# A change to a kernel

A Trainium2 kernel in Tile for eight cores. Each change is traced through the code before it is run; then its result is given, and at the end why.

## The inputs

From the reference program:

~~~python
kernel_name = 'mk_xattn_ffn_d1_seqx_r4_966a7a'
~~~

The reference program's inputs, by name, type and shape, before any split over the cores:

~~~text
x: bfloat16 [4, 512, 512]
ctx_512: bfloat16 [4, 512, 128]
L0_xattn_W: bfloat16 [1, 256]
L0_xattn_b: bfloat16 [1]
L0_ffn_gate_w: bfloat16 [16, 512]
L0_ffn_expert_gate_up: bfloat16 [16, 704, 512]
L0_ffn_expert_down: bfloat16 [16, 512, 352]
L0_ffn_shared_gate_up: bfloat16 [2816, 512]
L0_ffn_shared_down: bfloat16 [512, 1408]
L0_ffn_shared_gate_vec: bfloat16 [1, 512]
~~~

## The kernel

This version passes the check below.

~~~python
import numpy as np
import ml_dtypes
import concourse.bass as bass
from concourse import mybir
BF = mybir.dt.bfloat16
F32 = mybir.dt.float32
ALU = mybir.AluOpType
ACT = mybir.ActivationFunctionType
P = 128
H = 512
KT = 4
E = 16
I = 352
SI = 1408
C = 96
NT = 2
SHARD = ("core_a", "core_b", "hbm")
G8 = [list(range(8))]
def input_shard_spec():
    return {
        "x": (("core_a", "core_b"), "hbm", None),
        "ctx_512": (("core_a", "core_b"), None, None),
        "L0_ffn_expert_gate_up": (SHARD, None, None),
        "L0_ffn_expert_down": (SHARD, None, None),
    }
C1 = 64
C2 = 32
def _consts():
    p = np.arange(P)
    ident = np.eye(P)
    upper = (p[:, None] < p[None, :]).astype(np.float32)
    iota = np.broadcast_to(np.concatenate([np.arange(1, 65), -np.arange(33, 97)])[None, :], (P, P))
    sel = np.zeros((P, 4, P))
    for a in range(2):
        for m in range(P):
            r = m // 16
            sel[2 * r + a, a, m] = 1
            sel[16 + 2 * r + a, 2 + a, m] = 1
    cb = np.concatenate([upper, iota, sel.reshape(P, 4 * P)], axis=1)
    cf = np.zeros((P, 9), np.float32)
    for j in range(4):
        cf[:, j] = 16 * j + (p % 16) + 1
        cf[:, 4 + j] = -(16 * (j + 2) + (p % 16) + 1)
    cf[:, 8] = -0.5
    return ident.astype(ml_dtypes.bfloat16), cb.astype(ml_dtypes.bfloat16), cf
def kernel(tc, ins, outs):
    nc = tc.nc
    x, ctx = ins["x"], ins["ctx_512"]
    W, b = ins["L0_xattn_W"], ins["L0_xattn_b"]
    gate_w, egu, edn = ins["L0_ffn_gate_w"], ins["L0_ffn_expert_gate_up"], ins["L0_ffn_expert_down"]
    sgu, sdn, svec = ins["L0_ffn_shared_gate_up"], ins["L0_ffn_shared_down"], ins["L0_ffn_shared_gate_vec"]
    id_np, cb_np, cf_np = _consts()
    id_d = nc.inline_tensor(id_np, name="ident")
    cb_d = nc.inline_tensor(cb_np, name="cbf")
    cf_d = nc.inline_tensor(cf_np, name="cf32")
    with (
        tc.sbuf_pool(name="one", bufs=1) as one,
        tc.sbuf_pool(name="wk", bufs=3) as wk,
        tc.psum_pool(name="ps", bufs=1) as ps,
    ):
        def psum(tag, bufs, dtype=F32):
            return ps.tile([P, 512 if dtype == F32 else 1024], dtype, tag=tag, bufs=bufs, name=tag)
        def gu(dtype=F32):
            return psum("gu", 4, dtype)
        def dn(dtype=F32):
            return psum("dn", 2, dtype)
        x_t = [one.tile([P, H], BF, name=f"x{t}") for t in range(NT)]
        cx = one.tile([P, 4, P], BF, name="cx")
        cxo = one.tile([P, 2, P], BF, name="cxo")
        ident = one.tile([P, P], BF, name="ident")
        cb = one.tile([P, cb_np.shape[1]], BF, name="cb")
        cf = one.tile([P, 9], F32, name="cf")
        wij = one.tile([P, 2], BF, name="wij")
        bt = one.tile([P, 1], BF, name="bt")
        gw = one.tile([E + 1, H], BF, name="gw")
        zero = one.tile([P, 512], BF, name="zero")
        nc.vector.memset(zero[:], 0.0)
        nc.scalar.dma_start(out=cx[:], in_=ctx[0].rearrange("(n p) d -> p n d", p=P))
        nc.sync.dma_start(out=ident[:], in_=id_d[:, :])
        nc.scalar.dma_start(out=gw[:E], in_=gate_w[:, :])
        nc.sync.dma_start(out=x_t[0][:], in_=x[0, 0:P, :])
        nc.scalar.dma_start(out=gw[E:E + 1], in_=svec[:, :])
        nc.sync.dma_start(out=x_t[1][:], in_=x[0, P:2 * P, :])
        with nc.allow_non_contiguous_dma(reason="tiny column loads"):
            nc.gpsimd.dma_start(out=wij[:], in_=W[0].rearrange("(n p) -> p n", p=P))
            nc.gpsimd.dma_start(out=bt[:], in_=b[:].unsqueeze(0).to_broadcast([P, 1]))
        nc.gpsimd.dma_start(out=cf[:], in_=cf_d[:, :])
        pid = nc.sync.partition_id()
        half = pid % 2
        nc.sync.dma_start(
            out=cxo[:], in_=ctx[0, bass.ds(half * 256, 256), :].rearrange("(n p) d -> p n d", p=P)
        )
        nc.gpsimd.dma_start(out=cb[:], in_=cb_d[:, :])
        upper = cb[:, 0:128]
        iota = cb[:, 128:256]
        sel = cb[:, 256:768].rearrange("p (n m) -> p n m", n=4)
        ones = one.tile([P, P], BF, name="ones")
        nc.gpsimd.memset(ones[:], 1.0)
        id32 = one.tile([P, P], F32, name="id32")
        nc.gpsimd.tensor_copy(out=id32[:], in_=ident[:])
        def warm(n):
            for _ in range(n):
                d = gu()
                nc.tensor.matmul(d[:], lhsT=zero[:, :P], rhs=zero[:], start=True, stop=True)
        warm(7)
        sguT = one.tile([P, KT, 2 * SI], BF, name="sguT")
        sdnT = one.tile([P, SI // P, H], BF, name="sdnT")
        for lo, hi in ((0, 256), (256, 768), (768, 1408)):
            for o in (0, SI):
                nc.sync.dma_start_transpose(out=sguT[:, :, o + lo:o + hi], in_=sgu[o + lo:o + hi, :])
        eguT = [one.tile([P, KT, 2 * I], BF, name=f"eguT{a}") for a in range(2)]
        ednT = [one.tile([P, 3, H], BF, name=f"ednT{a}") for a in range(2)]
        nc.sync.dma_start_transpose(out=sdnT[:], in_=sdn[:, :])
        for a in range(2):
            nc.sync.dma_start_transpose(out=eguT[a][:], in_=egu[a])
        edn_r = [one.tile([P, 4, I], BF, name=f"ednr{a}") for a in range(2)]
        for a in range(2):
            nc.sync.dma_start(out=edn_r[a][:], in_=edn[a].rearrange("(n p) i -> p n i", p=P))
        def stats(src, eps, nm):
            st = wk.tile([P, 6], F32, name=nm + "st")
            nc.vector.bn_stats(out=st[:], in_=src)
            mv = one.tile([P, 2], F32, name=nm + "mv")
            nc.vector.bn_aggr(out=mv[:], in_=st[:])
            ve = wk.tile([P, 1], F32, name=nm + "ve")
            nc.vector.tensor_scalar(out=ve[:], in0=mv[:, 1:2], scalar1=eps, scalar2=None, op0=ALU.add)
            rstd = one.tile([P, 1], F32, name=nm + "rs")
            nc.gpsimd.tensor_tensor(out=rstd[:], in0=ve[:], in1=cf[:, 8:9], op=ALU.pow)
            return mv, rstd
        m1 = [stats(x_t[t][:], 1e-5, f"a{t}") for t in range(NT)]
        cxT = one.tile([P, 4, P], BF, name="cxT")
        cxoT = one.tile([P, 2, P], BF, name="cxoT")
        wjb = one.tile([P, P], BF, name="wjb")
        nc.gpsimd.tensor_copy(out=wjb[:], in_=wij[:, 1:2].to_broadcast([P, P]))
        hb = one.tile([P, 1], F32, name="hb")
        nc.gpsimd.tensor_scalar(out=hb[:], in0=bt[:], scalar1=0.5, scalar2=None, op0=ALU.mult)
        tp = gu(BF)
        for n in range(4):
            nc.tensor.transpose(tp[:, n * P:(n + 1) * P], cx[:, n, :], ident[:])
        nc.vector.tensor_copy(out=cxT[:], in_=tp[:, :512].rearrange("p (n m) -> p n m", n=4))
        sj = psum("sc", 2)
        nc.tensor.matmul(sj[:], lhsT=wjb[:], rhs=cxT[:].rearrange("p n m -> p (n m)"), start=True, stop=True)
        tp = gu(BF)
        for n in range(2):
            nc.tensor.transpose(tp[:, n * P:(n + 1) * P], cxo[:, n, :], ident[:])
        nc.scalar.copy(out=cxoT[:], in_=tp[:, :256].rearrange("p (n m) -> p n m", n=2))
        sip = dn()
        sib = one.tile([P, NT], F32, name="sib")
        for t in range(NT):
            nc.tensor.matmul(sip[:, t:t + 1], lhsT=cxoT[:, t, :], rhs=wij[:, 0:1], start=True, stop=True)
        nc.scalar.activation(out=sib[:], in_=sip[:, 0:NT], func=ACT.Identity, bias=hb[:], scale=0.5)
        z, th = [], []
        for t in range(NT):
            h_ = wk.tile([P, H], F32, name="th", bufs=2)
            nc.scalar.activation(out=h_[:], in_=sj[:], func=ACT.Tanh, bias=sib[:, t:t + 1], scale=0.5)
            th.append(h_)
        sas = []
        for t in range(NT):
            sa = wk.tile([P, 1], F32, name="sa")
            nc.vector.tensor_scalar(
                out=sa[:], in0=m1[t][1][:], scalar1=0.4 / 0.3, scalar2=1.0 / 0.3, op0=ALU.mult, op1=ALU.add
            )
            sas.append(sa)
        gwT = one.tile([P, KT, E + 1], BF, name="gwT")
        gwc = one.tile([P, KT, E + 1], F32, name="gwc")
        tp = gu(BF)
        for k in range(KT):
            nc.tensor.transpose(tp[:, k * 32:k * 32 + E + 1], gw[:, k * P:(k + 1) * P], ident[:E + 1, :E + 1])
        nc.vector.tensor_copy(out=gwT[:], in_=tp[:, :128].rearrange("p (k e) -> p k e", k=KT)[:, :, :E + 1])
        gs = dn()
        for k in range(KT):
            nc.tensor.matmul(gs[:, :E + 1], lhsT=ones[:], rhs=gwT[:, k, :], start=(k == 0), stop=(k == KT - 1))
        nc.vector.scalar_tensor_tensor(
            out=gwc[:], in0=gs[:, :E + 1].unsqueeze(1).to_broadcast([P, KT, E + 1]), scalar=-1.0 / H,
            in1=gwT[:], op0=ALU.mult, op1=ALU.add,
        )
        warm(3)
        for t in range(NT):
            zt = one.tile([P, H], F32, name=f"z{t}")
            nc.vector.scalar_tensor_tensor(
                out=zt[:], in0=x_t[t][:], scalar=sas[t][:], in1=th[t][:], op0=ALU.mult, op1=ALU.add
            )
            z.append(zt)
        mask = [one.tile([P, E], BF, name=f"mask{t}") for t in range(NT)]
        pw = [one.tile([P, 2 * E], BF, name=f"pw{t}") for t in range(NT)]
        gat = [one.tile([P, E, C1], BF, name=f"gat{t}") for t in range(NT)]
        ls_, mx_, m2 = [], [], []
        for t in range(NT):
            m2.append(stats(z[t][:], 1e-5 / 0.09, f"b{t}"))
        for t in range(NT):
            tp = gu()
            for k in range(KT):
                nc.tensor.transpose(tp[:, k * P:(k + 1) * P], z[t][:, k * P:(k + 1) * P], id32[:])
            zT = wk.tile([P, KT, P], F32, name="zT", bufs=2)
            nc.scalar.copy(out=zT[:], in_=tp[:].rearrange("p (k m) -> p k m", k=KT))
            lg = dn()
            for k in range(KT):
                nc.tensor.matmul(
                    lg[:, :E + 1], lhsT=zT[:, k, :], rhs=gwc[:, k, :], start=(k == 0), stop=(k == KT - 1)
                )
            ls = wk.tile([P, E + 1], F32, name="ls")
            nc.vector.tensor_copy(out=ls[:], in_=lg[:, :E + 1])
            mx = wk.tile([P, 8], F32, name="mx")
            nc.vector.max(out=mx[:], in_=ls[:, :E])
            nc.vector.tensor_scalar(out=mask[t][:], in0=ls[:, :E], scalar1=mx[:, 3:4], scalar2=None, op0=ALU.is_ge)
            pp = dn()
            nc.tensor.matmul(pp[:, :E], lhsT=upper, rhs=mask[t][:], start=True, stop=True)
            nc.vector.scalar_tensor_tensor(
                out=pw[t][:, 0:E], in0=pp[:, :E], scalar=float(-C if t else 1), in1=mask[t][:], op0=ALU.add, op1=ALU.mult
            )
            ls_.append(ls)
            mx_.append(mx)
            for q in range(2):
                nc.vector.tensor_tensor(
                    out=gat[t][:, 8 * q:8 * q + 8, :],
                    in0=iota[:, t * C1:(t + 1) * C1].unsqueeze(1).to_broadcast([P, 8, C1]),
                    in1=pw[t][:, 8 * q:8 * q + 8].unsqueeze(2).to_broadcast([P, 8, C1]), op=ALU.is_equal,
                )
        hh, hT = [], one.tile([P, KT, NT * P], BF, name="hT")
        for t in range(NT):
            mv, rstd = m2[t]
            nb = wk.tile([P, 1], F32, name="nb")
            nc.vector.tensor_scalar(out=nb[:], in0=mv[:, 0:1], scalar1=rstd[:], scalar2=-1.0, op0=ALU.mult, op1=ALU.mult)
            h_ = one.tile([P, H], BF, name=f"hh{t}")
            nc.scalar.activation(out=h_[:], in_=z[t][:], func=ACT.Identity, bias=nb[:], scale=rstd[:])
            hh.append(h_)
            tp = gu(BF)
            for k in range(KT):
                nc.tensor.transpose(tp[:, k * P:(k + 1) * P], h_[:, k * P:(k + 1) * P], ident[:])
            cp = nc.scalar.copy if t else nc.vector.tensor_copy
            cp(out=hT[:, :, t * P:(t + 1) * P], in_=tp[:, :512].rearrange("p (k m) -> p k m", k=KT))
        gsig = one.tile([P, NT], F32, name="gsig")
        x1 = []
        for t in range(NT):
            mv, rstd = m2[t]
            nm = wk.tile([P, 1], F32, name="nm")
            nc.vector.tensor_scalar(out=nm[:], in0=mx_[t][:, 0:1], scalar1=rstd[:], scalar2=-1.0, op0=ALU.mult, op1=ALU.mult)
            ex = wk.tile([P, E], F32, name="ex")
            nc.scalar.activation(out=ex[:], in_=ls_[t][:, :E], func=ACT.Exp, bias=nm[:], scale=rstd[:])
            sg = wk.tile([P, 1], F32, name="sg")
            hr = wk.tile([P, 1], F32, name="hr")
            nc.vector.tensor_scalar(out=hr[:], in0=rstd[:], scalar1=0.5, scalar2=None, op0=ALU.mult)
            nc.scalar.activation(out=sg[:], in_=ls_[t][:, E:E + 1], func=ACT.Tanh, scale=hr[:])
            nc.vector.tensor_scalar(out=gsig[:, t:t + 1], in0=sg[:], scalar1=0.5, scalar2=0.5, op0=ALU.mult, op1=ALU.add)
            em = wk.tile([P, E], F32, name="em")
            es = wk.tile([P, 1], F32, name="es")
            nc.vector.scalar_tensor_tensor(
                out=em[:], in0=ex[:], scalar=1.0, in1=mask[t][:], op0=ALU.mult, op1=ALU.mult, accum_out=es[:]
            )
            rs = wk.tile([P, 1], F32, name="rs")
            nc.vector.reciprocal(out=rs[:], in_=es[:])
            nc.vector.tensor_scalar(out=pw[t][:, E:2 * E], in0=em[:], scalar1=rs[:], scalar2=None, op0=ALU.mult)
            sb_ = wk.tile([P, 1], F32, name="sb")
            nc.vector.tensor_scalar(
                out=sb_[:], in0=m1[t][0][:, 0:1], scalar1=m1[t][1][:], scalar2=-0.4, op0=ALU.mult, op1=ALU.mult
            )
            nc.vector.tensor_scalar(out=sb_[:], in0=sb_[:], scalar1=0.3, scalar2=None, op0=ALU.add)
            x1t = one.tile([P, H], F32, name=f"x1{t}")
            nc.gpsimd.tensor_scalar(out=x1t[:], in0=z[t][:], scalar1=0.3, scalar2=sb_[:], op0=ALU.mult, op1=ALU.add)
            x1.append(x1t)
        send1 = one.tile([P, 8, KT, 2 * C1], BF, name="send1")
        send2 = one.tile([P, 8, KT, 2 * C2], BF, name="send2")
        recv1 = one.tile([P, 8, KT, 2, C1], BF, name="recv1")
        recv2 = one.tile([P, 8, KT, 2, C2], BF, name="recv2")
        for q in range(2):
            for k in range(KT):
                pt = psum("sc", 2)
                nc.tensor.matmul(
                    pt[:], lhsT=hh[0][:, k * P:(k + 1) * P],
                    rhs=gat[0][:, 8 * q:8 * q + 8, :].rearrange("p e c -> p (e c)"), start=True, stop=False,
                )
                nc.tensor.matmul(
                    pt[:].rearrange("p (e c) -> p e c", e=8)[:, :, C2:C1], lhsT=hh[1][:, k * P:(k + 1) * P],
                    rhs=gat[1][:, 8 * q:8 * q + 8, 0:C2], start=False, stop=True,
                )
                cp = nc.vector.tensor_copy if k % 2 else nc.scalar.copy
                cp(out=send1[:, 4 * q:4 * q + 4, k, :], in_=pt[:].rearrange("p (s f) -> p s f", s=4))
        for k in range(KT):
            pt = psum("sc", 2)
            nc.tensor.matmul(
                pt[:], lhsT=hh[1][:, k * P:(k + 1) * P], rhs=gat[1][:, :, C2:C1], start=True, stop=True,
            )
            cp = nc.vector.tensor_copy if k % 2 else nc.scalar.copy
            cp(out=send2[:, :, k, :], in_=pt[:].rearrange("p (s f) -> p s f", s=8))
        pwT = one.tile([2 * E, NT * P], BF, name="pwT")
        tp = dn(BF)
        for t in range(NT):
            nc.tensor.transpose(tp[:2 * E, t * P:(t + 1) * P], pw[t][:], ident[:])
        nc.scalar.copy(out=pwT[:], in_=tp[:2 * E, :NT * P])
        sct = []
        for a in range(2):
            pb = dn()
            nc.tensor.matmul(pb[:, :256], lhsT=sel[:2 * E, a, :], rhs=pwT[:], start=True, stop=True)
            nc.tensor.matmul(pb[:, 256:512], lhsT=sel[:2 * E, 2 + a, :], rhs=pwT[:], start=True, stop=True)
            pbs = one.tile([P, 512], BF, name=f"pbs{a}")
            nc.scalar.copy(out=pbs[:], in_=pb[:])
            s = one.tile([P, NT, 4, P], BF, name=f"sct{a}")
            for t in range(NT):
                for j in range(4):
                    nc.vector.scalar_tensor_tensor(
                        out=s[:, t, j], in0=pbs[:, t * P:(t + 1) * P], scalar=cf[:, 4 * t + j:4 * t + j + 1],
                        in1=pbs[:, 256 + t * P:256 + (t + 1) * P], op0=ALU.is_equal, op1=ALU.mult,
                    )
            sct.append(s)
        shm = one.tile([P, SI // P, 256], BF, name="shm")
        for i in range(SI // P):
            pg, pu = gu(), gu()
            for ptile, off in ((pg, 0), (pu, SI)):
                for k in range(KT):
                    nc.tensor.matmul(
                        ptile[:, :256], lhsT=sguT[:, k, off + i * P:off + (i + 1) * P], rhs=hT[:, k, :],
                        start=(k == 0), stop=(k == KT - 1),
                    )
            sg = wk.tile([P, 256], BF, name="sgs")
            nc.scalar.activation(out=sg[:], in_=pg[:, :256], func=ACT.Silu)
            nc.vector.tensor_tensor(out=shm[:, i, :], in0=pu[:, :256], in1=sg[:], op=ALU.mult)
        def shared_down(t):
            pd = dn()
            for i in range(SI // P):
                nc.tensor.matmul(
                    pd[:], lhsT=shm[:, i, t * P:(t + 1) * P], rhs=sdnT[:, i, :],
                    start=(i == 0), stop=(i == SI // P - 1),
                )
            nc.vector.scalar_tensor_tensor(
                out=x1[t][:], in0=pd[:], scalar=gsig[:, t:t + 1], in1=x1[t][:], op0=ALU.mult, op1=ALU.add
            )
        shared_down(0)
        for a in range(2):
            for i in range(3):
                w = 96 if i == 2 else P
                tp = dn(BF)
                for m in range(4):
                    nc.tensor.transpose(tp[:w, m * P:(m + 1) * P], edn_r[a][:, m, i * P:i * P + w], ident[:])
                cp = nc.vector.tensor_copy if i % 2 else nc.scalar.copy
                cp(out=ednT[a][:w, i, :], in_=tp[:w, :512])
        yR = [[one.tile([P, nj * H], BF, name=f"yR{p}{a}") for a in range(2)] for p, nj in enumerate((4, 2))]
        allo = [one.tile([P, 8, H], BF, name="allo0"), one.tile([P, 2, 8, 256], BF, name="allo1")]
        fin = [one.tile([P, H], BF, name=f"fin{t}") for t in range(NT)]
        o = outs[0][:, :, :].flatten_outer_dims().rearrange("(r t p) f -> t p r f", r=8, t=NT)
        with tc.collective(
            replica_groups=G8,
            shared_outs=[recv1[:], recv2[:], *(yR[p][a][:] for p in range(2) for a in range(2)), allo[0][:], allo[1][:]],
            sems=9,
        ) as cc:
            sem = list(cc.sems)
            for s_, (src, dst) in enumerate(((send1, recv1), (send2, recv2))):
                inc = cc.remote_dma_broadcast_einops(
                    dst[:].rearrange("p r k a c -> p r (k a c)"), src[:].rearrange("p s k f -> p s (k f)"),
                    remote_sem=sem[s_], rearrange="R p S f -> S p R f",
                )
                cc.wait_inc(sem[s_], inc, acquire=[dst[:]])
            for p, (rv, cw, nj) in enumerate(((recv1, C1, 4), (recv2, C2, 2))):
                ncol = 8 * cw
                for a in range(2):
                    hm = one.tile([P, 3, 4, 8, 16], BF, name=f"hm{p}{a}", tag=f"hm{a}")
                    y = one.tile([P, nj * H], BF, name=f"y{p}{a}", tag=f"y{a}", padded_shape=[P, 4 * H])
                    for i in range(3):
                        w = 96 if i == 2 else P
                        pg, pu = gu(), gu()
                        for u, ptile in enumerate((pg, pu)):
                            for k in range(KT):
                                c0 = u * I + i * P
                                nc.tensor.matmul(
                                    ptile[:w, :ncol], lhsT=eguT[a][:, k, c0:c0 + w], rhs=rv[:, :, k, a, :],
                                    start=(k == 0), stop=(k == KT - 1),
                                )
                        sg = wk.tile([P, ncol], BF, name=f"sge{p}")
                        nc.scalar.activation(out=sg[:w], in_=pg[:w, :ncol], func=ACT.Silu)
                        nc.vector.tensor_tensor(
                            out=hm[:w, i, :nj].rearrange("p j s c -> p s j c"),
                            in0=pu[:w, :ncol].rearrange("p (s j c) -> p s j c", s=8, j=nj),
                            in1=sg[:w].rearrange("p (s j c) -> p s j c", s=8, j=nj), op=ALU.mult,
                        )
                    for j in range(nj):
                        pd = dn()
                        for i in range(3):
                            w = 96 if i == 2 else P
                            nc.tensor.matmul(
                                pd[:], lhsT=hm[:w, i, j].rearrange("p s c -> p (s c)"), rhs=ednT[a][:w, i, :],
                                start=(i == 0), stop=(i == 2),
                            )
                        cp = nc.vector.tensor_copy if j % 2 else nc.scalar.copy
                        cp(out=y[:, j * H:(j + 1) * H], in_=pd[:])
                    s_ = 2 + 2 * p + a
                    inc = cc.remote_dma_broadcast_einops(
                        yR[p][a][:], y[:], remote_sem=sem[s_], rearrange="R (S c) f -> S (R c) f",
                    )
                    cc.wait_inc(sem[s_], inc, acquire=[yR[p][a][:]])
                if p == 0:
                    pc = psum("sc", 2)
                    for a in range(2):
                        for j in range(4):
                            nc.tensor.matmul(
                                pc[:], lhsT=sct[a][:, 0, j], rhs=yR[0][a][:, j * H:(j + 1) * H],
                                start=(a == 0 and j == 0), stop=(a == 1 and j == 3),
                            )
                    nc.vector.tensor_tensor(out=fin[0][:], in0=pc[:], in1=x1[0][:], op=ALU.add)
                    inc = cc.remote_dma_broadcast_einops(
                        allo[0][:], fin[0][:], remote_sem=sem[6], repeat="R p f -> S p R f",
                    )
                    cc.wait_inc(sem[6], inc, acquire=[allo[0][:]])
                    nc.sync.dma_start(out=o[0], in_=allo[0][:])
                    pch = [psum("sc", 2) for _ in range(2)]
                if p == 1:
                    shared_down(1)
                for h in range(2):
                    c = slice(h * 256, (h + 1) * 256)
                    for a in range(2):
                        for j in range(2):
                            src = yR[p][a]
                            j0 = j + 2 * (1 - p)
                            nc.tensor.matmul(
                                pch[h][:, :256], lhsT=sct[a][:, 1, 2 * p + j],
                                rhs=src[:, j0 * H + h * 256:j0 * H + (h + 1) * 256],
                                start=(p == 0 and a == 0 and j == 0), stop=(p == 1 and a == 1 and j == 1),
                            )
                    if p == 0:
                        continue
                    nc.vector.tensor_tensor(out=fin[1][:, c], in0=pch[h][:, :256], in1=x1[1][:, c], op=ALU.add)
                    inc = cc.remote_dma_broadcast_einops(
                        allo[1][:, h], fin[1][:, c], remote_sem=sem[7 + h], repeat="R p f -> S p R f",
                    )
                    cc.wait_inc(sem[7 + h], inc, acquire=[allo[1][:, h]])
                    nc.sync.dma_start(out=o[1, :, 0:4, c], in_=allo[1][:, h, 0:4])
                    nc.scalar.dma_start(out=o[1, :, 4:8, c], in_=allo[1][:, h, 4:8])
~~~

## The check

Each version is built for the chip and then run in the instruction-level simulator with its race detector on. The run must end, and the outputs must be finite and agree with the reference within bounds. A version can fail by a data race, a semaphore race, a deadlock, NaN or inf, wrong values, a read of memory that it has not written, or a refusal by the build. The simulator fills memory that was never written with NaN and refuses most reads of bytes that still belong to an earlier tile. Tile gives a tile its slot at its first write; tiles of one tag take their slots in the order in which the code first writes them, while other ready work may be reordered; a deadlock over slots is found when the kernel is built.

## Change 1, to the kernel above

~~~diff
--- before.py
+++ after.py
@@ -36,22 +36,24 @@
             r = m // 16
             sel[2 * r + a, a, m] = 1
             sel[16 + 2 * r + a, 2 + a, m] = 1
-    cb = np.concatenate([upper, iota, sel.reshape(P, 4 * P)], axis=1)
+    cb = np.concatenate([upper, iota], axis=1)
     cf = np.zeros((P, 9), np.float32)
     for j in range(4):
         cf[:, j] = 16 * j + (p % 16) + 1
         cf[:, 4 + j] = -(16 * (j + 2) + (p % 16) + 1)
     cf[:, 8] = -0.5
-    return ident.astype(ml_dtypes.bfloat16), cb.astype(ml_dtypes.bfloat16), cf
+    bf = ml_dtypes.bfloat16
+    return ident.astype(bf), cb.astype(bf), sel.reshape(P, 4 * P).astype(bf), cf
 def kernel(tc, ins, outs):
     nc = tc.nc
     x, ctx = ins["x"], ins["ctx_512"]
     W, b = ins["L0_xattn_W"], ins["L0_xattn_b"]
     gate_w, egu, edn = ins["L0_ffn_gate_w"], ins["L0_ffn_expert_gate_up"], ins["L0_ffn_expert_down"]
     sgu, sdn, svec = ins["L0_ffn_shared_gate_up"], ins["L0_ffn_shared_down"], ins["L0_ffn_shared_gate_vec"]
-    id_np, cb_np, cf_np = _consts()
+    id_np, cb_np, sel_np, cf_np = _consts()
     id_d = nc.inline_tensor(id_np, name="ident")
     cb_d = nc.inline_tensor(cb_np, name="cbf")
+    sel_d = nc.inline_tensor(sel_np, name="sel")
     cf_d = nc.inline_tensor(cf_np, name="cf32")
     with (
         tc.sbuf_pool(name="one", bufs=1) as one,
@@ -66,15 +68,12 @@
             return psum("dn", 2, dtype)
         x_t = [one.tile([P, H], BF, name=f"x{t}") for t in range(NT)]
         cx = one.tile([P, 4, P], BF, name="cx")
-        cxo = one.tile([P, 2, P], BF, name="cxo")
         ident = one.tile([P, P], BF, name="ident")
         cb = one.tile([P, cb_np.shape[1]], BF, name="cb")
         cf = one.tile([P, 9], F32, name="cf")
         wij = one.tile([P, 2], BF, name="wij")
         bt = one.tile([P, 1], BF, name="bt")
         gw = one.tile([E + 1, H], BF, name="gw")
-        zero = one.tile([P, 512], BF, name="zero")
-        nc.vector.memset(zero[:], 0.0)
         nc.scalar.dma_start(out=cx[:], in_=ctx[0].rearrange("(n p) d -> p n d", p=P))
         nc.sync.dma_start(out=ident[:], in_=id_d[:, :])
         nc.scalar.dma_start(out=gw[:E], in_=gate_w[:, :])
@@ -85,24 +84,14 @@
             nc.gpsimd.dma_start(out=wij[:], in_=W[0].rearrange("(n p) -> p n", p=P))
             nc.gpsimd.dma_start(out=bt[:], in_=b[:].unsqueeze(0).to_broadcast([P, 1]))
         nc.gpsimd.dma_start(out=cf[:], in_=cf_d[:, :])
-        pid = nc.sync.partition_id()
-        half = pid % 2
-        nc.sync.dma_start(
-            out=cxo[:], in_=ctx[0, bass.ds(half * 256, 256), :].rearrange("(n p) d -> p n d", p=P)
-        )
         nc.gpsimd.dma_start(out=cb[:], in_=cb_d[:, :])
         upper = cb[:, 0:128]
         iota = cb[:, 128:256]
-        sel = cb[:, 256:768].rearrange("p (n m) -> p n m", n=4)
+        sel = one.tile([P, 4, P], BF, name="sel")
+        pid = nc.tensor.partition_id()
+        own = (pid % 2) * 2
         ones = one.tile([P, P], BF, name="ones")
         nc.gpsimd.memset(ones[:], 1.0)
-        id32 = one.tile([P, P], F32, name="id32")
-        nc.gpsimd.tensor_copy(out=id32[:], in_=ident[:])
-        def warm(n):
-            for _ in range(n):
-                d = gu()
-                nc.tensor.matmul(d[:], lhsT=zero[:, :P], rhs=zero[:], start=True, stop=True)
-        warm(7)
         sguT = one.tile([P, KT, 2 * SI], BF, name="sguT")
         sdnT = one.tile([P, SI // P, H], BF, name="sdnT")
         for lo, hi in ((0, 256), (256, 768), (768, 1408)):
@@ -116,147 +105,208 @@
         edn_r = [one.tile([P, 4, I], BF, name=f"ednr{a}") for a in range(2)]
         for a in range(2):
             nc.sync.dma_start(out=edn_r[a][:], in_=edn[a].rearrange("(n p) i -> p n i", p=P))
-        def stats(src, eps, nm):
-            st = wk.tile([P, 6], F32, name=nm + "st")
-            nc.vector.bn_stats(out=st[:], in_=src)
-            mv = one.tile([P, 2], F32, name=nm + "mv")
-            nc.vector.bn_aggr(out=mv[:], in_=st[:])
-            ve = wk.tile([P, 1], F32, name=nm + "ve")
-            nc.vector.tensor_scalar(out=ve[:], in0=mv[:, 1:2], scalar1=eps, scalar2=None, op0=ALU.add)
-            rstd = one.tile([P, 1], F32, name=nm + "rs")
-            nc.gpsimd.tensor_tensor(out=rstd[:], in0=ve[:], in1=cf[:, 8:9], op=ALU.pow)
-            return mv, rstd
-        m1 = [stats(x_t[t][:], 1e-5, f"a{t}") for t in range(NT)]
-        cxT = one.tile([P, 4, P], BF, name="cxT")
-        cxoT = one.tile([P, 2, P], BF, name="cxoT")
-        wjb = one.tile([P, P], BF, name="wjb")
-        nc.gpsimd.tensor_copy(out=wjb[:], in_=wij[:, 1:2].to_broadcast([P, P]))
-        hb = one.tile([P, 1], F32, name="hb")
-        nc.gpsimd.tensor_scalar(out=hb[:], in0=bt[:], scalar1=0.5, scalar2=None, op0=ALU.mult)
-        tp = gu(BF)
-        for n in range(4):
-            nc.tensor.transpose(tp[:, n * P:(n + 1) * P], cx[:, n, :], ident[:])
-        nc.vector.tensor_copy(out=cxT[:], in_=tp[:, :512].rearrange("p (n m) -> p n m", n=4))
-        sj = psum("sc", 2)
-        nc.tensor.matmul(sj[:], lhsT=wjb[:], rhs=cxT[:].rearrange("p n m -> p (n m)"), start=True, stop=True)
-        tp = gu(BF)
-        for n in range(2):
-            nc.tensor.transpose(tp[:, n * P:(n + 1) * P], cxo[:, n, :], ident[:])
-        nc.scalar.copy(out=cxoT[:], in_=tp[:, :256].rearrange("p (n m) -> p n m", n=2))
-        sip = dn()
-        sib = one.tile([P, NT], F32, name="sib")
-        for t in range(NT):
-            nc.tensor.matmul(sip[:, t:t + 1], lhsT=cxoT[:, t, :], rhs=wij[:, 0:1], start=True, stop=True)
-        nc.scalar.activation(out=sib[:], in_=sip[:, 0:NT], func=ACT.Identity, bias=hb[:], scale=0.5)
-        z, th = [], []
-        for t in range(NT):
-            h_ = wk.tile([P, H], F32, name="th", bufs=2)
-            nc.scalar.activation(out=h_[:], in_=sj[:], func=ACT.Tanh, bias=sib[:, t:t + 1], scale=0.5)
-            th.append(h_)
-        sas = []
-        for t in range(NT):
-            sa = wk.tile([P, 1], F32, name="sa")
-            nc.vector.tensor_scalar(
-                out=sa[:], in0=m1[t][1][:], scalar1=0.4 / 0.3, scalar2=1.0 / 0.3, op0=ALU.mult, op1=ALU.add
+        nc.sync.dma_start(out=sel[:], in_=sel_d[:, :].rearrange("p (n m) -> p n m", n=4))
+        EN = mybir.EngineType
+        V, G, A, T = nc.vector, nc.gpsimd, nc.scalar, nc.tensor
+        def tile1(shape, dtype, name):
+            return one.tile(shape, dtype, name=name)
+        cxT = tile1([P, 4, P], BF, "cxT")
+        wjb, wib, hb = tile1([P, P], BF, "wjb"), tile1([P, P], BF, "wib"), tile1([P, 1], F32, "hb")
+        sjb, sib = tile1([P, 4], F32, "sjb"), tile1([P, NT], F32, "sib")
+        thT = tile1([P, KT, 256], F32, "thT")
+        th = [wk.tile([P, H], F32, name="th", bufs=2) for _ in range(NT)]
+        xT = [wk.tile([P, KT, P], BF, name="xT", bufs=2) for _ in range(NT)]
+        gwT, gwc = tile1([P, KT, E + 1], BF, "gwT"), tile1([P, KT, E + 1], F32, "gwc")
+        gwh = tile1([P, 2, KT, E + 1], BF, "gwh")
+        def pair(shape, dtype, name):
+            return [one.tile(shape, dtype, name=f"{name}{t}") for t in range(NT)]
+        s6 = pair([P, 6], F32, "s6")
+        mv1, mv2 = pair([P, 2], F32, "mv1"), pair([P, 2], F32, "mv2")
+        ve, rs1, rs2, sas = pair([P, 1], F32, "ve"), pair([P, 1], F32, "rs1"), pair([P, 1], F32, "rs2"), pair([P, 1], F32, "sas")
+        lx, ls, mx = pair([P, E + 1], F32, "lx"), pair([P, E + 1], F32, "ls"), pair([P, 8], F32, "mx")
+        z, hh, x1 = pair([P, H], F32, "z"), pair([P, H], BF, "hh"), pair([P, H], F32, "x1")
+        mask, pw = pair([P, E], BF, "mask"), pair([P, 2 * E], BF, "pw")
+        gat = pair([P, E, C1], BF, "gat")
+        nb, nm, hr, ex, em = pair([P, 1], F32, "nb"), pair([P, 1], F32, "nm"), pair([P, 1], F32, "hr"), pair([P, E], F32, "ex"), pair([P, E], F32, "em")
+        es, rs, sg, sb = pair([P, 1], F32, "es"), pair([P, 1], F32, "rs"), pair([P, 1], F32, "sg"), pair([P, 1], F32, "sb")
+        gsig = tile1([P, NT], F32, "gsig")
+        hT = tile1([P, KT, NT * P], BF, "hT")
+        def bn(src, t):
+            V.bn_stats(out=s6[t][:], in_=src)
+        def aggr(mv, t):
+            V.bn_aggr(out=mv[t][:], in_=s6[t][:])
+        def veps(mv, t, eps):
+            V.tensor_scalar(out=ve[t][:], in0=mv[t][:, 1:2], scalar1=eps, scalar2=None, op0=ALU.add)
+        def rstd(dst, t):
+            G.tensor_tensor(out=dst[t][:], in0=ve[t][:], in1=cf[:, 8:9], op=ALU.pow)
+        def small(eng, out, in0, s1, s2=None, op0=ALU.mult, op1=None):
+            if op1 is None:
+                eng.tensor_scalar(out=out, in0=in0, scalar1=s1, scalar2=None, op0=op0)
+            else:
+                eng.tensor_scalar(out=out, in0=in0, scalar1=s1, scalar2=s2, op0=op0, op1=op1)
+        def onehot(eng, t, q):
+            eng.tensor_tensor(
+                out=gat[t][:, 8 * q:8 * q + 8, :],
+                in0=iota[:, t * C1:(t + 1) * C1].unsqueeze(1).to_broadcast([P, 8, C1]),
+                in1=pw[t][:, 8 * q:8 * q + 8].unsqueeze(2).to_broadcast([P, 8, C1]), op=ALU.is_equal,
             )
-            sas.append(sa)
-        gwT = one.tile([P, KT, E + 1], BF, name="gwT")
-        gwc = one.tile([P, KT, E + 1], F32, name="gwc")
-        tp = gu(BF)
-        for k in range(KT):
-            nc.tensor.transpose(tp[:, k * 32:k * 32 + E + 1], gw[:, k * P:(k + 1) * P], ident[:E + 1, :E + 1])
-        nc.vector.tensor_copy(out=gwT[:], in_=tp[:, :128].rearrange("p (k e) -> p k e", k=KT)[:, :, :E + 1])
-        gs = dn()
-        for k in range(KT):
-            nc.tensor.matmul(gs[:, :E + 1], lhsT=ones[:], rhs=gwT[:, k, :], start=(k == 0), stop=(k == KT - 1))
-        nc.vector.scalar_tensor_tensor(
-            out=gwc[:], in0=gs[:, :E + 1].unsqueeze(1).to_broadcast([P, KT, E + 1]), scalar=-1.0 / H,
-            in1=gwT[:], op0=ALU.mult, op1=ALU.add,
-        )
-        warm(3)
-        for t in range(NT):
-            zt = one.tile([P, H], F32, name=f"z{t}")
-            nc.vector.scalar_tensor_tensor(
-                out=zt[:], in0=x_t[t][:], scalar=sas[t][:], in1=th[t][:], op0=ALU.mult, op1=ALU.add
+        def four(tp, dst, eng):
+            cp = eng.copy if eng is A else eng.tensor_copy
+            cp(out=dst, in_=tp[:, :512].rearrange("p (k m) -> p k m", k=4))
+        with tc.manual_schedule(engines={EN.PE, EN.Activation, EN.DVE, EN.Pool}):
+            G.tensor_copy(out=wib[:], in_=wij[:, 0:1].to_broadcast([P, P]))
+            small(G, hb[:], bt[:], 0.5)
+            G.tensor_copy(out=wjb[:], in_=wij[:, 1:2].to_broadcast([P, P]))
+            tp = gu(BF)
+            for n in range(4):
+                T.transpose(tp[:, n * P:(n + 1) * P], cx[:, n, :], ident[:])
+            four(tp, cxT[:], V)
+            tpg = gu(BF)
+            for k in range(KT):
+                T.transpose(tpg[:, k * 32:k * 32 + E + 1], gw[:, k * P:(k + 1) * P], ident[:E + 1, :E + 1])
+            V.tensor_copy(out=gwT[:], in_=tpg[:, :128].rearrange("p (k e) -> p k e", k=KT)[:, :, :E + 1])
+            bn(x_t[0][:], 0)
+            tpx = [gu(BF), gu(BF)]
+            for k in range(KT):
+                T.transpose(tpx[0][:, k * P:(k + 1) * P], x_t[0][:, k * P:(k + 1) * P], ident[:])
+            cols = dn()
+            for n in range(4):
+                T.matmul(cols[:, n:n + 1], lhsT=cxT[:, n, :], rhs=wij[:, 1:2], start=True, stop=True)
+            A.activation(out=sjb[:], in_=cols[:, :4], func=ACT.Identity, bias=hb[:], scale=0.5)
+            si = psum("sc", 2)
+            T.matmul(
+                si[:, :256].rearrange("p (n m) -> p n m", n=2), lhsT=wib[:], rhs=cxT[:, bass.ds(own, 2), :],
+                start=True, stop=True,
             )
-            z.append(zt)
-        mask = [one.tile([P, E], BF, name=f"mask{t}") for t in range(NT)]
-        pw = [one.tile([P, 2 * E], BF, name=f"pw{t}") for t in range(NT)]
-        gat = [one.tile([P, E, C1], BF, name=f"gat{t}") for t in range(NT)]
-        ls_, mx_, m2 = [], [], []
-        for t in range(NT):
-            m2.append(stats(z[t][:], 1e-5 / 0.09, f"b{t}"))
-        for t in range(NT):
-            tp = gu()
-            for k in range(KT):
-                nc.tensor.transpose(tp[:, k * P:(k + 1) * P], z[t][:, k * P:(k + 1) * P], id32[:])
-            zT = wk.tile([P, KT, P], F32, name="zT", bufs=2)
-            nc.scalar.copy(out=zT[:], in_=tp[:].rearrange("p (k m) -> p k m", k=KT))
-            lg = dn()
-            for k in range(KT):
-                nc.tensor.matmul(
-                    lg[:, :E + 1], lhsT=zT[:, k, :], rhs=gwc[:, k, :], start=(k == 0), stop=(k == KT - 1)
-                )
-            ls = wk.tile([P, E + 1], F32, name="ls")
-            nc.vector.tensor_copy(out=ls[:], in_=lg[:, :E + 1])
-            mx = wk.tile([P, 8], F32, name="mx")
-            nc.vector.max(out=mx[:], in_=ls[:, :E])
-            nc.vector.tensor_scalar(out=mask[t][:], in0=ls[:, :E], scalar1=mx[:, 3:4], scalar2=None, op0=ALU.is_ge)
-            pp = dn()
-            nc.tensor.matmul(pp[:, :E], lhsT=upper, rhs=mask[t][:], start=True, stop=True)
-            nc.vector.scalar_tensor_tensor(
-                out=pw[t][:, 0:E], in0=pp[:, :E], scalar=float(-C if t else 1), in1=mask[t][:], op0=ALU.add, op1=ALU.mult
+            colt = dn()
+            for t in range(NT):
+                T.matmul(colt[:, t:t + 1], lhsT=cxT[:, bass.ds(own + t, 1), :], rhs=wij[:, 0:1], start=True, stop=True)
+            sj = psum("sc", 2)
+            T.matmul(sj[:], lhsT=wjb[:], rhs=cxT[:].rearrange("p n m -> p (n m)"), start=True, stop=True)
+            gs = gu()
+            for k in range(KT):
+                T.matmul(gs[:, :E + 1], lhsT=ones[:], rhs=gwT[:, k, :], start=(k == 0), stop=(k == KT - 1))
+            for k in range(KT):
+                T.transpose(tpx[1][:, k * P:(k + 1) * P], x_t[1][:, k * P:(k + 1) * P], ident[:])
+            for k in range(KT):
+                A.activation(out=thT[:, k, :], in_=si[:, :256], func=ACT.Tanh, bias=sjb[:, k:k + 1], scale=0.5)
+                if k == 0:
+                    A.activation(out=sib[:], in_=colt[:, :NT], func=ACT.Identity, bias=hb[:], scale=0.5)
+            for t in range(NT):
+                A.activation(out=th[t][:], in_=sj[:], func=ACT.Tanh, bias=sib[:, t:t + 1], scale=0.5)
+            aggr(mv1, 0)
+            V.scalar_tensor_tensor(
+                out=gwc[:], in0=gs[:, :E + 1].unsqueeze(1).to_broadcast([P, KT, E + 1]), scalar=-1.0 / H,
+                in1=gwT[:], op0=ALU.mult, op1=ALU.add,
             )
-            ls_.append(ls)
-            mx_.append(mx)
-            for q in range(2):
-                nc.vector.tensor_tensor(
-                    out=gat[t][:, 8 * q:8 * q + 8, :],
-                    in0=iota[:, t * C1:(t + 1) * C1].unsqueeze(1).to_broadcast([P, 8, C1]),
-                    in1=pw[t][:, 8 * q:8 * q + 8].unsqueeze(2).to_broadcast([P, 8, C1]), op=ALU.is_equal,
-                )
-        hh, hT = [], one.tile([P, KT, NT * P], BF, name="hT")
-        for t in range(NT):
-            mv, rstd = m2[t]
-            nb = wk.tile([P, 1], F32, name="nb")
-            nc.vector.tensor_scalar(out=nb[:], in0=mv[:, 0:1], scalar1=rstd[:], scalar2=-1.0, op0=ALU.mult, op1=ALU.mult)
-            h_ = one.tile([P, H], BF, name=f"hh{t}")
-            nc.scalar.activation(out=h_[:], in_=z[t][:], func=ACT.Identity, bias=nb[:], scale=rstd[:])
-            hh.append(h_)
-            tp = gu(BF)
-            for k in range(KT):
-                nc.tensor.transpose(tp[:, k * P:(k + 1) * P], h_[:, k * P:(k + 1) * P], ident[:])
-            cp = nc.scalar.copy if t else nc.vector.tensor_copy
-            cp(out=hT[:, :, t * P:(t + 1) * P], in_=tp[:, :512].rearrange("p (k m) -> p k m", k=KT))
-        gsig = one.tile([P, NT], F32, name="gsig")
-        x1 = []
-        for t in range(NT):
-            mv, rstd = m2[t]
-            nm = wk.tile([P, 1], F32, name="nm")
-            nc.vector.tensor_scalar(out=nm[:], in0=mx_[t][:, 0:1], scalar1=rstd[:], scalar2=-1.0, op0=ALU.mult, op1=ALU.mult)
-            ex = wk.tile([P, E], F32, name="ex")
-            nc.scalar.activation(out=ex[:], in_=ls_[t][:, :E], func=ACT.Exp, bias=nm[:], scale=rstd[:])
-            sg = wk.tile([P, 1], F32, name="sg")
-            hr = wk.tile([P, 1], F32, name="hr")
-            nc.vector.tensor_scalar(out=hr[:], in0=rstd[:], scalar1=0.5, scalar2=None, op0=ALU.mult)
-            nc.scalar.activation(out=sg[:], in_=ls_[t][:, E:E + 1], func=ACT.Tanh, scale=hr[:])
-            nc.vector.tensor_scalar(out=gsig[:, t:t + 1], in0=sg[:], scalar1=0.5, scalar2=0.5, op0=ALU.mult, op1=ALU.add)
-            em = wk.tile([P, E], F32, name="em")
-            es = wk.tile([P, 1], F32, name="es")
-            nc.vector.scalar_tensor_tensor(
-                out=em[:], in0=ex[:], scalar=1.0, in1=mask[t][:], op0=ALU.mult, op1=ALU.mult, accum_out=es[:]
-            )
-            rs = wk.tile([P, 1], F32, name="rs")
-            nc.vector.reciprocal(out=rs[:], in_=es[:])
-            nc.vector.tensor_scalar(out=pw[t][:, E:2 * E], in0=em[:], scalar1=rs[:], scalar2=None, op0=ALU.mult)
-            sb_ = wk.tile([P, 1], F32, name="sb")
-            nc.vector.tensor_scalar(
-                out=sb_[:], in0=m1[t][0][:, 0:1], scalar1=m1[t][1][:], scalar2=-0.4, op0=ALU.mult, op1=ALU.mult
-            )
-            nc.vector.tensor_scalar(out=sb_[:], in0=sb_[:], scalar1=0.3, scalar2=None, op0=ALU.add)
-            x1t = one.tile([P, H], F32, name=f"x1{t}")
-            nc.gpsimd.tensor_scalar(out=x1t[:], in0=z[t][:], scalar1=0.3, scalar2=sb_[:], op0=ALU.mult, op1=ALU.add)
-            x1.append(x1t)
+            veps(mv1, 0, 1e-5)
+            rstd(rs1, 0)
+            V.tensor_copy(out=gwh[:, 0], in_=gwc[:])
+            bn(x_t[1][:], 1)
+            V.tensor_tensor(out=gwh[:, 1], in0=gwc[:], in1=gwh[:, 0], op=ALU.subtract)
+            aggr(mv1, 1)
+            four(tpx[0], xT[0][:], V)
+            veps(mv1, 1, 1e-5)
+            rstd(rs1, 1)
+            small(V, sas[0][:], rs1[0][:], 0.4 / 0.3, 1.0 / 0.3, ALU.mult, ALU.add)
+            four(tpx[1], xT[1][:], V)
+            small(V, sas[1][:], rs1[1][:], 0.4 / 0.3, 1.0 / 0.3, ALU.mult, ALU.add)
+            lgx = dn()
+            for n in range(2):
+                for k in range(KT):
+                    T.matmul(
+                        lgx[:, :E + 1], lhsT=xT[0][:, k, :], rhs=gwh[:, n, k, :],
+                        start=(n == 0 and k == 0), stop=(n == 1 and k == KT - 1),
+                    )
+            small(V, lx[0][:], lgx[:, :E + 1], sas[0][:])
+            lgt = [gu(), gu()]
+            lgx = dn()
+            for t in range(NT):
+                if t:
+                    for n in range(2):
+                        for k in range(KT):
+                            T.matmul(
+                                lgx[:, :E + 1], lhsT=xT[1][:, k, :], rhs=gwh[:, n, k, :],
+                                start=(n == 0 and k == 0), stop=(n == 1 and k == KT - 1),
+                            )
+                for k in range(KT):
+                    T.matmul(
+                        lgt[t][:, :E + 1], lhsT=thT[:, k, t * P:(t + 1) * P], rhs=gwc[:, k, :],
+                        start=(k == 0), stop=(k == KT - 1),
+                    )
+            def zz(eng, t):
+                eng.scalar_tensor_tensor(
+                    out=z[t][:], in0=x_t[t][:], scalar=sas[t][:], in1=th[t][:], op0=ALU.mult, op1=ALU.add
+                )
+            def logits(t):
+                V.tensor_tensor(out=ls[t][:], in0=lgt[t][:, :E + 1], in1=lx[t][:], op=ALU.add)
+            def top(t):
+                V.max(out=mx[t][:], in_=ls[t][:, :E])
+            def choose(t):
+                V.tensor_scalar(out=mask[t][:], in0=ls[t][:, :E], scalar1=mx[t][:, 3:4], scalar2=None, op0=ALU.is_ge)
+            def prefix(t):
+                pp = dn()
+                T.matmul(pp[:, :E], lhsT=upper, rhs=mask[t][:], start=True, stop=True)
+                return pp
+            def slots(t, pp):
+                V.scalar_tensor_tensor(
+                    out=pw[t][:, 0:E], in0=pp[:, :E], scalar=float(-C if t else 1), in1=mask[t][:], op0=ALU.add, op1=ALU.mult
+                )
+            def norm2(t):
+                small(V, nb[t][:], mv2[t][:, 0:1], rs2[t][:], -1.0, ALU.mult, ALU.mult)
+                A.activation(out=hh[t][:], in_=z[t][:], func=ACT.Identity, bias=nb[t][:], scale=rs2[t][:])
+                tp = gu(BF)
+                for k in range(KT):
+                    T.transpose(tp[:, k * P:(k + 1) * P], hh[t][:, k * P:(k + 1) * P], ident[:])
+                return tp
+            def expo(t):
+                small(V, nm[t][:], mx[t][:, 0:1], rs2[t][:], -1.0, ALU.mult, ALU.mult)
+                small(V, hr[t][:], rs2[t][:], 0.5)
+                A.activation(out=ex[t][:], in_=ls[t][:, :E], func=ACT.Exp, bias=nm[t][:], scale=rs2[t][:])
+                A.activation(out=sg[t][:], in_=ls[t][:, E:E + 1], func=ACT.Tanh, scale=hr[t][:])
+            zz(V, 0)
+            zz(V, 1)
+            small(V, lx[1][:], lgx[:, :E + 1], sas[1][:])
+            logits(0)
+            bn(z[0][:], 0)
+            top(0)
+            aggr(mv2, 0)
+            choose(0)
+            veps(mv2, 0, 1e-5 / 0.09)
+            rstd(rs2, 0)
+            pp0 = prefix(0)
+            bn(z[1][:], 1)
+            slots(0, pp0)
+            aggr(mv2, 1)
+            logits(1)
+            veps(mv2, 1, 1e-5 / 0.09)
+            rstd(rs2, 1)
+            onehot(G, 0, 1)
+            tph = [norm2(0), None]
+            top(1)
+            choose(1)
+            pp1 = prefix(1)
+            onehot(V, 0, 0)
+            tph[1] = norm2(1)
+            slots(1, pp1)
+            four(tph[0], hT[:, :, 0:P], V)
+            onehot(V, 1, 0)
+            onehot(V, 1, 1)
+            four(tph[1], hT[:, :, P:2 * P], A)
+            for t in range(NT):
+                expo(t)
+            for t in range(NT):
+                small(V, gsig[:, t:t + 1], sg[t][:], 0.5, 0.5, ALU.mult, ALU.add)
+                V.scalar_tensor_tensor(
+                    out=em[t][:], in0=ex[t][:], scalar=1.0, in1=mask[t][:], op0=ALU.mult, op1=ALU.mult, accum_out=es[t][:]
+                )
+            for t in range(NT):
+                V.reciprocal(out=rs[t][:], in_=es[t][:])
+                small(G, sb[t][:], mv1[t][:, 0:1], rs1[t][:], -0.4, ALU.mult, ALU.mult)
+            for t in range(NT):
+                small(V, pw[t][:, E:2 * E], em[t][:], rs[t][:])
+                small(G, sb[t][:], sb[t][:], 0.3, None, ALU.add)
+                G.tensor_scalar(out=x1[t][:], in0=z[t][:], scalar1=0.3, scalar2=sb[t][:], op0=ALU.mult, op1=ALU.add)
         send1 = one.tile([P, 8, KT, 2 * C1], BF, name="send1")
         send2 = one.tile([P, 8, KT, 2 * C2], BF, name="send2")
         recv1 = one.tile([P, 8, KT, 2, C1], BF, name="recv1")
~~~

### Trace

1. Hunks in order.
 - `_consts`: `sel` leaves `cb`, which shrinks to 256 columns; a new DRAM constant `sel_d`.
 - Tiles and loads: `cxo`, `zero`, `id32`, `warm` and the sync-side `partition_id` go; a `sel` tile and `own = (pid % 2) * 2` on the tensor engine come in.
 - Large hunk: `sel` is loaded on sync after `edn_r`. The front end becomes a `tc.manual_schedule` block over PE, Activation, DVE and Pool, with PSUM tags gu (4), dn (2) and sc (2), and new tiles `thT`, `xT`, `gwh`, `wib`, `sjb`, `lx` and per-t pairs.

2. Does a later line use a removed name? The kept code reads `hh`, `gat`, `pw`, `hT`, `gsig`, `x1`, `sel` and `cf`. Each is rebuilt with its old shape: `gat` is [P, E, C1], `hT` is [P, KT, 256], `pw` is [P, 32]. `zero`, `id32`, `warm`, `stats`, `m1` and `m2` have no remaining reader. The kept `sel[:2 * E, a, :]` and `sel[:2 * E, 2 + a, :]` read the new tile, which the whole-tile DMA fills.

3. Does the dynamic index select the same context rows? The old load took rows `half * 256 + n * 128 + p`. `cxT[:, n, m]` holds row `n*128+m`, so `own` = 0 or 2 gives blocks 0,1 or 2,3. `bass.ds(own, 2)` ends at 4 at most, and `bass.ds(own + t, 1)` reaches index 3 at most. Both are inside the tile. `own` comes from `nc.tensor.partition_id()`, the engine that executes these matmuls.

4. Are the matmul shapes legal? For `si`, lhsT `wib` is [128,128], rhs is [128,2,128], and the output is 256 fp32 columns of one bank. For `colt`, lhsT is [128,1,128], a three-dimensional stationary operand with 128 weights, rhs is [128,1], and the output is one column. Existing code passes three-dimensional moving operands, but no printed existing line has a stationary operand with a kept unit dimension at a register offset. Its start is partition 0 and its step is one element, so the partition rule of the Trainium skill's SBUF page holds. Whether the builder's shape check takes the unit dimension is not shown in the printed lines; that is left as residual risk.

5. Are `th` and its transpose equal? `cols[m,n]` is the wj product for key n*128+m, and `sjb = 0.5*cols + hb`. `si` carries the wi product for each of the 256 own tokens on every partition. Thus `thT[m,k,tok]` is tanh(0.5*si + 0.5*sj + hb). `th[t][tok,j]` is tanh(0.5*sj + sib), with `sib = 0.5*colt + hb`. Each has `hb` once and they are transposes of each other.

6. Do the split logits equal the old ones? The old logits were z·gwc with z = sas·x + th. The new ones are `lx = sas * (x·gwh0 + x·gwh1)` plus `lgt = th·gwc`. For `lgx` the loop starts at n=0,k=0 and stops at n=1,k=3: eight matmuls with one start. `gwh[:, 1]` holds `gwc - gwh[:, 0]` rounded to bf16, so the pair leaves about 2^-17 relative error, and x is bf16 already. `lgt[t]` takes four fp32 matmuls. A flip of the fourth and fifth experts would need a gap near 1e-5 or less; possible but improbable. In `cols` and `colt` each start clears bits of the bank, not data, by the Trainium skill's PSUM page, and nothing accumulates afterwards, so earlier columns stay.

7. Can the fixed order deadlock over gu? First writes run: tp, tpg, tpx0, gs, tpx1, lgt0, lgt1, tph0, tph1.
 - The fifth, tpx1, needs tp released: `four(tp, cxT[:], V)` is the first DVE instruction and waits only for PE's first four transposes.
 - The sixth, lgt0, needs tpg: the `gwT` copy is the second DVE instruction.
 - The seventh, lgt1, needs gs: its reader `gwc` stands before `four(tpx[0], ...)` on DVE and before the lgx matmuls.
 - tph0 needs tpx0, read by `four(tpx[0], ...)`; tph1 needs tpx1, read by `four(tpx[1], ...)`. Both readers are earlier in the code.

 `tpx` asks for both tiles before `gs`, but slots come at first write, and the call order would also put only released tiles in the way.

8. And dn and sc? The first writes of dn are cols, colt, lgx(0), lgx(1), pp0, pp1. lgx(0) waits for `sjb` on ACT; lgx(1) waits for `sib`, issued after the k=0 tanh, which needs only `si` and `sjb`. pp0 waits for `small(V, lx[0][:], ...)`, issued before lgt. pp1 waits for `small(V, lx[1][:], ...)`, issued before `prefix(0)`. In sc, si and sj take the two slots, and the later `pt` tiles come after the tanh reads. Every wait points backwards in one program order, so in-order queues cannot close a cycle.

9. Cross-engine waits, by engine. DVE reaches `gwc` needing gs, and PE reaches gs after sj, which needs `wjb` from Pool's third instruction. Pool's `rstd(rs1, 0)` needs `veps`, already issued by DVE. `onehot(G, 0, 1)` needs `slots(0, pp0)`, earlier on DVE, which needs pp0 on PE, which needs `choose(0)`. Nothing waits on a later instruction.

10. Reused scratch: `s6[t]` is rewritten by `bn(z[t])` after `aggr(mv1, t)`, and `ve[t]` by the second `veps` after `rstd(rs1, t)` on Pool read it. Both hazards are ordinary tile accesses, so dependencies are generated. `lgx` is rebound after its first reader; `small(V, lx[1][:], lgx...)` reads the second tile, as intended.

11. Engine legality: Pool gets `wib`, `wjb`, `hb`, pow, one-hot, `sb` and `x1`, all in SBUF, so the ban on Pool touching PSUM holds. `logits` has one PSUM and one SBUF input on DVE, within the one-PSUM-input limit. Both `gat[0]` halves and both `gat[1]` halves are written (G 0,1; V 0,0; V 1,0; V 1,1), covering what `send1` and `send2` read. `pw[t][:, E:]` is filled before the `pwT` transposes.

12. The tail: `sb = -0.4*mean*rs1 + 0.3` uses `small(G, ..., 0.3, None, ALU.add)`, whose positional `op0` is add. `x1`, `gsig` and `pw` match the old formulas. Space: `thT` 4096, `xT` 2048, `gwh` 272 and `wib` 256 bytes replace `zT` 4096, `zero` 1024 and three 512-byte tiles; growth is negligible.

13. Weighing: arithmetic, slot order and queue order all close. The riskiest new access is the register-offset stationary read `cxT[:, bass.ds(own + t, 1), :]`; its contents are closed by `four(tp, cxT[:], V)` and its bounds by `own = (pid % 2) * 2`, while builder acceptance stays a modest doubt. The forecast is that the version passes; a build refusal at that operand would be the likeliest alternative.

Verdict before the run: it passes the check (chance of passing: 77 in 100).

### Result

The version was refused by the build.

~~~text
AssertionError: tensor_tensor on nc.gpsimd: is_equal with in0 dt.bfloat16, in1 dt.bfloat16 and out dt.bfloat16 has no Pool-engine datapath: with a floating-point out the Pool engine runs only pow, or add, subtract and mult on floating-point inputs (neuron-cc: NCC_IBIR766 "the Pool engine only supports pow/add/subtract/mult for float TensorTensor", or NCC_IXCG966 / NCC_IXCG083 when in0 is a 32- or 64-bit integer); use nc.vector.tensor_tensor
~~~

## Trying a fix

The message refuses a `tensor_tensor` on `nc.gpsimd` with `is_equal` and `in0`, `in1` and `out` all bfloat16. `G` is `nc.gpsimd`, and `onehot` compares the bfloat16 `iota` with `pw[t]` into the bfloat16 `gat[t]`; only `onehot(G, 0, 1)` gives it that engine. The earlier kernel built all four halves on `nc.vector`, so this line of the change set the fault off. Step 11 tested Pool for PSUM access, not for the operation. With a floating-point output Pool takes pow, add, subtract and mult only; the `pow` in `rstd` is allowed, and no other Pool `tensor_tensor` is printed. A repair can move the comparison to VectorE, with the same operands and values. Naming `V` in that call does so and leaves the rest of the manual order intact.

~~~diff
--- before.py
+++ after.py
@@ -282,5 +282,5 @@
             veps(mv2, 1, 1e-5 / 0.09)
             rstd(rs2, 1)
-            onehot(G, 0, 1)
+            onehot(V, 0, 1)
             tph = [norm2(0), None]
             top(1)
~~~

The comparison becomes the same form as the three halves already on the Vector engine. Its input comes from `slots(0, pp0)`, earlier in that queue, and it takes no new tile or slot, so no cycle can arise. A second refusal could have been hidden: the stationary read at `own + t` with its unit dimension, or Pool's `sb` line with a pointer scalar. The values close as traced, so a pass is the likelier result. Chance of passing: 73 in 100.

The patched version passed the check.

The run confirms that the engine of `onehot(G, 0, 1)` was the fault and that neither risk in the forecast led to a refusal; the patched version was not run on a chip. The patch cures the fault for the check. It gives up Pool's share of the one-hot work, and the call now precedes the `nb` of `norm2(0)` in Vector's fixed order; directly after `onehot(V, 0, 0)` was another place.

## Why change 1 failed

The deciding rule comes from the build's message: an engine change must suit the operation and the dtypes, and for a floating-point output Pool's `tensor_tensor` has a short list of operations that lacks comparisons. Before the change the literal `nc.vector.tensor_tensor` protected this comparison; the helper's `eng` argument opened the way to Pool.

On a chip. The build refuses this version, so no program exists and nothing reaches a chip.

The trace in hindsight. Step 11 went wrong: "Pool gets `wib`, `wjb`, `hb`, pow, one-hot, `sb` and `x1`, all in SBUF, so the ban on Pool touching PSUM holds." It took the operation for granted. Step 9 had already met `onehot(G, 0, 1)` and checked only its wait order.

The printed code showed the move of a floating-point comparison to Pool; the rule itself was first seen in the message.

Step 4 placed its build doubt on `cxT[:, bass.ds(own + t, 1), :]`. The patched version keeps that line and passes, so it was no fault for the check; step 13 ranked the wrong operand as the likeliest refusal. The slot counts of steps 7 and 8 hold.

To carry over. When a change moves a `tensor_tensor` from VectorE to Pool, check its operation against its dtypes as well as its memory: with a floating-point output the builder accepts only pow, or add, subtract and mult on floating-point inputs, so an `is_equal` one-hot in bfloat16 is refused.
